# A change to a kernel

A Trainium2 kernel in raw Bass. Each change is traced through the code before it is run; then its result is given, and at the end why.

## The inputs

From the reference program:

~~~python
kernel_name = 'mk_flamingo_gated_d1_seqx_r8_a2ba96'
~~~

The reference program's inputs, by name, type and shape:

~~~text
x: float32 [4, 256, 256]
ctx_1024: float32 [4, 256, 128]
fside_BxSx2_0: float32 [4, 256, 2]
g_xattn: float32 [1]
g_ffn: float32 [1]
L0_xattn_Wq: float32 [256, 256]
L0_xattn_Wkv: float32 [128, 512]
L0_xattn_Wout: float32 [256, 256]
L0_xattn_bout: float32 [256]
L0_ffn_sw1: float32 [2, 256, 176]
L0_ffn_sb1: float32 [2, 176]
L0_ffn_sw2: float32 [2, 176, 256]
L0_ffn_sb2: float32 [2, 256]
L0_ffn_rw1: float32 [32, 256, 176]
L0_ffn_rb1: float32 [32, 176]
L0_ffn_rw2: float32 [32, 176, 256]
L0_ffn_rb2: float32 [32, 256]
L0_ffn_router_w: float32 [256, 32]
L0_ffn_router_b: float32 [32]
~~~

## The kernel

This version passes the check below. Parts that the changes do not touch are left out, as marked.

~~~python
from contextlib import ExitStack
import numpy as np
import concourse.bass as bass
from concourse import mybir
ALU = mybir.AluOpType
ACT = mybir.ActivationFunctionType
AX = mybir.AxisListType
F32 = mybir.dt.float32
F32R = mybir.dt.float32r
BF16 = mybir.dt.bfloat16
P = 128
WARM_UP, WARM_START = 14, 8
# ... lines 13 to 16 left out
):
    B, N, D = x.shape
    C = ctx.shape[2]
    HD = 8
    H = D // HD
    NT = B * N // P
    TB = N // P
    KD = D // P
    GH = 4
# ... lines 26 to 31 stand in the diff
    EPS = 1e-5
    NS, _, HID = sw1.shape
    NE = rw1.shape[0]
    TOPK = 6
    RT = NE * HID // P
    assert RT * P == NE * HID and HALF == BANK and C == P
# ... lines 38 to 43 stand in the diff
        def sb(name, shape, dt=F32, where=keep):
            return where.enter_context(nc.sbuf_tensor(name, shape, dt))
        def sem(name):
            return keep.enter_context(nc.semaphore(name))
        x_sb = sb("x_sb", [P, NT, D])
        gx = sb("gx", [P, 1])
        gf = sb("gf", [P, 1])
        ident = sb("ident", [P, P])
        ident_b = sb("ident_b", [P, P], BF16)
# ... lines 53 to 58 left out
        wout_sb = sb("wout_sb", [P, KD, D])
        bout_sb = sb("bout_sb", [P, D])
# ... lines 61 to 63 left out
        b1cols = sb("b1cols", [P, TILES])
        b1half = sb("b1half", [P, SHT])
        b2_sb = sb("b2_sb", [NE + NS, D])
        attn = sb("attn", [P, NT, D])
# ... lines 68 to 70 left out
        def sa(name, shape, dt=F32):
            return sb(name, shape, dt, early)
# ... lines 73 to 81 left out
        xn = sa("xn", [P, B, TB, D])
        xnT = sa("xnT", [P, B, TB, KD, P])
        ctxT = sa("ctxT", [P, NT, P])
        qk32 = [sa(f"qk32{i}", [P, 2, TB, D]) for i in range(2)]
        Qx = sa("Qx", [P, NT, H, HR], F32R)
        Kx = sa("Kx", [P, NT, H, HR], F32R)
# ... lines 88 to 98 stand in the diff
                  for v in probs]
        early.close()
        w1h = [sb(f"w1h{i}", [P, KD, P], F32R) for i in range(3)]
        w1l = [sb(f"w1l{i}", [P, KD, P], F32R) for i in range(3)]
        w2h = [sb(f"w2h{i}", [P, D], F32R) for i in range(3)]
        w2l = [sb(f"w2l{i}", [P, D], F32R) for i in range(3)]
        hot = sb("hot", [3 * NE, NE], BF16)
        owner = sb("owner", [3 * NE, RT * P], BF16)
# ... lines 107 to 112 left out
        xT32 = sb("xT32", [P, KD, TOK])
        xTh = sb("xTh", [P, KD, TOK], F32R)
        xTl = sb("xTl", [P, KD, TOK], F32R)
# ... lines 116 to 128 left out
        psum = keep.enter_context(nc.psum_tensor("psum", [P, 8, BANK], F32))
        banks = [psum[:, i, :] for i in range(8)]
        x_ld = [sem(f"x_ld{b}") for b in range(B)]
        w_ld = [sem(f"w_ld{c}") for c in range(2)]
        pos_ld, ctx_ld, wq_ld, wkv_ld, gate_ld, out_w_ld, bias_ld, b2_ld = (
            sem(n) for n in ("pos_ld", "ctx_ld", "wq_ld", "wkv_ld", "gate_ld", "out_w_ld", "bias_ld", "b2_ld"))
        ws_ld = sem("ws_ld")
# ... lines 136 to 142 stand in the diff
            sem(n) for n in ("ang_ok", "trig_ok", "xn_ok", "xT_mm", "xT_ok", "cT_mm", "cT_ok"))
        q_mm, kv_mm, rot_ok, qkv_read, hi_ok, lo_ok, v_ok = (
            sem(n) for n in ("q_mm", "kv_mm", "rot_ok", "qkv_read", "hi_ok", "lo_ok", "v_ok"))
        t_mm, t_ok, s_mm, s_max, mhi_ok, m_ok, t2_mm, q2_ok, st_mm, exp_ok, pv_mm, o_ok, ot_mm, rd_ok, norm_ok = (
# ... lines 147 to 169 stand in the diff
            return v.partition_broadcast(n)
        block = keep.enter_context(nc.Block())
        @block.sync
        def _(sp):
            for b in range(B):
                sp.dma_start(x_sb[:, TB * b:TB * b + TB, :], xf[:, TB * b:TB * b + TB, :]).then_inc(x_ld[b], 16)
            sp.dma_start(wq_sb[:, :, :], wq.rearrange("(k p) n -> p k n", p=P)).then_inc(wq_ld, 16)
            sp.dma_start(wkv_sb[:, :], wkv).then_inc(wkv_ld, 16)
            sp.dma_start(wout_sb[:, :, :], wout.rearrange("(k p) n -> p k n", p=P)).then_inc(out_w_ld, 16)
            sp.dma_start(rtw_sb[:, :, :], router_w.rearrange("(k p) n -> p k n", p=P)).then_inc(out_w_ld, 16)
            sp.dma_start(bout_sb[:, :], rows_to_partitions(bout, P)).then_inc(out_w_ld, 16)
            sp.dma_start(rtb_sb[:, :], rows_to_partitions(router_b, P)).then_inc(out_w_ld, 16)
            sp.dma_start(b2_sb[0:NE, :], rb2).then_inc(b2_ld, 16)
            sp.dma_start(b2_sb[NE:NE + NS, :], sb2).then_inc(b2_ld, 16)
            sp.wait_ge(b1_clear, 1)
            sp.dma_start(b1rows[0:RT, :], rb1.rearrange("e h -> (e h)").rearrange("(t p) -> t p", p=P)).then_inc(bias_ld, 16)
# ... lines 186 to 188 left out
            sp.dma_start(b1rows[SB_ROW + SFULL:TILES, 0:SREST],
                         sflat[SFULL * P:NS * HID].rearrange("(t p) -> t p", t=1)).then_inc(bias_ld, 16)
            sp.wait_ge(kd_clear, 1)
            for i in range(GROUPS):
                sp.wait_ge(t_ok, i + 1)
                if i >= 4:
                    sp.wait_ge(st_mm, 4 * (i - 3))
# ... lines 196 to 202 stand in the diff
            for c in range(2):
                e0, e1 = c * NE // 2, (c + 1) * NE // 2
                for k in range(KD):
                    sp.dma_start(w1d[:, k, e0:e1, :], w1v[:, k, e0:e1, :]).then_inc(w_ld[c], 16)
                t0, t1 = c * RT // 2, (c + 1) * RT // 2
                sp.dma_start(w2[:, t0:t1, :], w2v[:, t0:t1, :]).then_inc(w_ld[c], 16)
            for b in range(B):
                sp.wait_ge(res_ok, b + 1)
                sp.dma_start(of[:, TB * b:TB * b + TB, :], res[:, TB * b:TB * b + TB, :]).then_inc(stored, 16)
            sp.wait_ge(stored, 16 * B)
        @block.gpsimd
        def _(pool):
            steps = [0]
            def then(ins):
                steps[0] += 1
                ins.then_inc(pool_step, 1)
                pool.wait_ge(pool_step, steps[0])
            pool.memset(b1rows[:, :], 0.0).then_inc(b1_clear, 1)
            then(pool.memset(ident[:, :], 0.0))
            then(pool.affine_select(out=ident[:, :], in_=ident[:, :], compare_op=ALU.not_equal, fill=1.0,
                                    base=0, pattern=[[-1, P]], channel_multiplier=1))
            pool.tensor_copy(ident_b[:, :], ident[:, :]).then_inc(ident_ok, 1)
            pool.memset(Qx[:, :, :, R_MAX:HR].bitcast(F32), 0.0).then_inc(pads_ok, 1)
# ... lines 226 to 233 stand in the diff
                q32, k32 = (qk32[b % 2][:, n].rearrange("p t (h d) -> p t h d", d=HD) for n in range(2))
# ... lines 235 to 266 stand in the diff
                cols = slice(half * HALF, (half + 1) * HALF)
# ... lines 268 to 279 stand in the diff
                pool.wait_ge(w_ld[c], 16 * (KD + 1))
                with pool.Fori(c * RT // 4, (c + 1) * RT // 4) as it:
                    for j in range(2):
                        t = it * 2 + (SHT + j)
                        k = (SHT + j) % 2
                        r = it * 2 + j
                        src1 = w1[:, :, bass.ds(r * P, P)]
# ... lines 287 to 289 left out
                        pool.tensor_copy(w1h[k][:, :, :], src1).then_inc(ws_hi, 1)
                        pool.wait_ge(ws_hi, t * 2 + 1)
                        pool.nop().then_inc(pool_sync, 1)
                        pool.tensor_tensor(w1l[k][:, :, :], src1, w1h[k][:, :, :], ALU.subtract).then_inc(ws_ok, 1)
                        pool.wait_ge(y_mm, t - 1)
                        pool.nop().then_inc(pool_sync, 1)
                        pool.tensor_copy(w2h[k][:, :], src2).then_inc(ws_hi, 1)
                        pool.wait_ge(ws_hi, t * 2 + 2)
                        pool.nop().then_inc(pool_sync, 1)
                        pool.tensor_tensor(w2l[k][:, :], src2, w2h[k][:, :], ALU.subtract).then_inc(ws_ok, 1)
        @block.scalar
        def _(act):
            act.dma_start(pos_sb[:, :, :], pos.rearrange("b (t p) a -> p (b t) a", p=P)).then_inc(pos_ld, 16)
            act.dma_start(ctx_sb[:, :, :], ctx.rearrange("b (t p) c -> p (b t) c", p=P)).then_inc(ctx_ld, 16)
            act.dma_start(gx[:, :], rows_to_partitions(g_xattn, P)).then_inc(gate_ld, 16)
# ... lines 305 to 307 left out
            def square_root(n, tiles):
                act.wait_ge(veps_ok, n)
                act.activation(root[:, tiles], veps[:, tiles], ACT.Sqrt).then_inc(root_ok, 1)
            def evacuate(b):
                act.wait_ge(xT_mm, b + 1)
                act.activation(xnT[:, b], A_XT[b % 2].rearrange("p (t k q) -> p t k q", t=TB, k=KD), ACT.Copy).then_inc(xT_ok, 1)
            for c in range(2):
                act.wait_ge(cT_mm, c + 1)
                act.activation(ctxT[:, c * NT // 2:(c + 1) * NT // 2, :], A_CT[c].rearrange("p (t q) -> p t q", q=P),
                               ACT.Copy).then_inc(cT_ok, 1)
# ... lines 318 to 330 stand in the diff
                rows = slice(TB * b, TB * b + TB)
                q32, k32 = (qk32[b % 2][:, n].rearrange("p t (h d) -> p t h d", d=HD) for n in range(2))
                act.wait_ge(rot_ok, 2 * b + 1)
                act.activation(Kx[:, rows, :, 0:HD], k32, ACT.Copy).then_inc(hi_ok, 1)
                act.activation(Kx[:, rows, :, HD:2 * HD], k32, ACT.Copy)
                act.wait_ge(rot_ok, 2 * b + 2)
                act.activation(Qx[:, rows, :, 0:HD], q32, ACT.Copy).then_inc(hi_ok, 1)
                act.activation(Qx[:, rows, :, 2 * HD:3 * HD], q32, ACT.Copy).then_inc(qkv_read, 1)
# ... lines 339 to 342 left out
            for k in range(KD):
                act.dma_start(w1s[:, k, :].rearrange("p (e h) -> p e h", h=HID),
                              sw1.rearrange("e (k p) h -> p k e h", p=P)[:, k]).then_inc(ws_ld, 16)
            sflat2 = sw2.rearrange("e h n -> (e h) n")
            act.dma_start(w2s[:, 0:SFULL, :], sflat2[0:SFULL * P, :].rearrange("(t p) n -> p t n", p=P)).then_inc(ws_ld, 16)
            act.dma_start(w2s[0:SREST, SFULL, :], sflat2[SFULL * P:NS * HID, :]).then_inc(ws_ld, 16)
            for b in range(B):
# ... lines 350 to 355 left out
                if b == B - 2:
                    evacuate_t(1)
                    act.wait_ge(gate_ld, 32)
                    act.activation(gx[:, :], gx[:, :], ACT.Tanh).then_inc(act_step, 1)
                    act.activation(gf[:, :], gf[:, :], ACT.Tanh).then_inc(act_step, 1)
            def exponentials(g, n):
                kt, hp = n // 2, n % 2
                if n == 0 and g >= 2:
                    act.wait_ge(pv_mm, 2 * (g - 1))
                act.wait_ge(st_mm, 4 * g + n + 1)
                act.activation(probs[g % 2][:, kt, 2 * hp:2 * hp + 2, :],
                               ST_BANK[(4 * g + n) % 3][:, :].rearrange("p (h q) -> p h q", h=2),
# ... lines 368 to 395 stand in the diff
                    act.wait_ge(pj_mm, b - 1)
                act.activation(attnT[:, b % 2], C_AT.rearrange("p (t k q) -> p t k q", t=TB, k=KD), ACT.Copy).then_inc(aT_ok, 1)
# ... lines 398 to 404 stand in the diff
                cols = slice(TB * b * P, TB * (b + 1) * P)
                act.activation(xT32[:, :, cols].rearrange("p k (t q) -> p k t q", t=TB),
                               C_XT[b].rearrange("p (t k q) -> p k t q", t=TB, k=KD), ACT.Copy).then_inc(x2T_ok, 1)
            def second_rows_high(b):
                cols = slice(TB * b * P, TB * (b + 1) * P)
                act.wait_ge(x2T_ok, b + 1)
# ... lines 411 to 419 stand in the diff
            act.activation(lgT[:, :], C_RTT[:, 0:N], ACT.Copy).then_inc(lgT_ok, 1)
            second_rows_high(B - 1)
            act.wait_ge(sub_ok, 1)
            act.activation(pr[:, :, :], lg[:, :, :], ACT.Exp).then_inc(pexp_ok, 1)
            act.wait_ge(b1_ok, 2)
            def relu_static(u):
# ... lines 426 to 430 left out
                act.activation(hr[half][0:rows, :], H_BANK[half][0:rows, :], ACT.Relu,
                               bias=b1half[0:rows, t:t + 1], scale=1.0 / NS).then_inc(relu_ok, 1)
# ... lines 433 to 435 left out
                act.activation(hh[t % 2][0:rows, half * HALF:(half + 1) * HALF], hr[half][0:rows, :],
                               ACT.Copy).then_inc(hh_ok, 1)
            for u in range(2 * SHT):
                relu_static(u)
            for n, half in enumerate((1, 0)):
                act.wait_ge(gT_mm, n + 2)
                act.activation(gTf[:, half * HALF:(half + 1) * HALF], G_BANK[half][0:NE + NS, :],
                               ACT.Copy).then_inc(gTf_ok, 1)
            with act.Fori(0, RT // 2) as it:
                for j in range(2):
                    for half in range(2):
# ... lines 447 to 450 left out
                        act.activation(hr[half][:, :], H_BANK[half][:, :], ACT.Relu,
                                       bias=b1cols[:, bass.ds(it * 2 + j, 1)]).then_inc(relu_ok, 1)
# ... lines 453 to 456 left out
        def _(dve):
            steps = [0]
            def then(ins):
                steps[0] += 1
                ins.then_inc(dve_step, 1)
                dve.wait_ge(dve_step, steps[0])
# ... lines 463 to 487 left out
            def variances(first, n):
                rows = slice(first, first + n)
                for t in range(first, first + n):
                    ins = dve.bn_aggr(mv[:, t, :], stats[:, t, :])
                then(ins)
                dve.tensor_scalar(veps[:, rows], mv[:, rows, 1], EPS, None, ALU.add).then_inc(veps_ok, 1)
# ... lines 494 to 507 left out
            def multiply_turns(b, n, psum):
# ... lines 509 to 511 left out
                src = psum.rearrange("p t (h d) -> p t h d", d=HD)
                if b >= 2:
                    dve.wait_ge(rot_ok, 2 * (b - 1))
# ... lines 515 to 518 left out
            def add_turns(b, n):
# ... lines 520 to 526 left out
                dve.tensor_tensor(pairs[2][:, :, 1], pairs[0][:, :, 1], pairs[1][:, :, 0], ALU.add).then_inc(rot_ok, 1)
# ... lines 528 to 536 left out
            dve.tensor_copy(cos8[:, :, :, :], trig[:, 1].unsqueeze(3).to_broadcast([P, NT, 4, 2]))
            dve.tensor_copy(sin8[:, :, :, 0], trig[:, 0])
            then(dve.tensor_scalar(sin8[:, :, :, 1], trig[:, 0], -1.0, None, ALU.mult))
            for b in range(B):
                dve.wait_ge(v_ok, TB * (b + 1))
# ... lines 542 to 552 stand in the diff
                    dve.wait_ge(m_ok, i - 1)
                dve.wait_ge(s_mm, 4 * i + n + 1)
# ... lines 555 to 604 stand in the diff
            residual(B - 1)
# ... lines 606 to 611 stand in the diff
                                  C_RT[:, t * P:(t + 1) * P].rearrange("p (b e) -> p b e", b=B),
                                  rtb_sb[:, :].unsqueeze(1).to_broadcast([P, B, NE]), ALU.add).then_inc(lg_ok, 1)
            def per_expert(v):
                return v.unsqueeze(2).to_broadcast([P, NT, NE])
            dve.wait_ge(lg_ok, TB)
            then(dve.tensor_reduce(red[:, 0], lg[:, :, :], AX.X, ALU.max))
            dve.tensor_tensor(lg[:, :, :], lg[:, :, :], per_expert(red[:, 0]), ALU.subtract).then_inc(sub_ok, 1)
# ... lines 619 to 653 left out
            with dve.Fori(0, RT // 2) as it:
                for j in range(2):
                    for half in range(2):
# ... lines 657 to 659 left out
                        cols = slice(half * HALF, (half + 1) * HALF)
# ... lines 661 to 682 left out
        def _(pe):
# ... lines 684 to 704 left out
            def keys_values(b):
# ... lines 706 to 709 left out
                for t in range(TB):
                    pe.matmul(A_KV[b % 2][:, t, :], ctxT[:, TB * b + t, :], wkv_sb[:, :], start=True, stop=True).then_inc(kv_mm, 1)
            def queries(b):
# ... lines 713 to 720 left out
                ins.then_inc(q_mm, 1)
# ... lines 722 to 733 left out
            def transposes(i):
                b, g = i // NG, i % NG
                if g == 0:
                    pe.wait_ge(qkv_read, b + 1)
# ... lines 738 to 748 stand in the diff
                qt, hp = n // 2, n % 2
                if n == 0:
                    pe.wait_ge(kd_ld[i % 4], 64 * (i // 4 + 1))
                    pe.wait_ge(t_ok, i + 1)
                if 4 * i + n >= 2:
# ... lines 754 to 768 stand in the diff
                if n == 0:
                    pe.wait_ge(q2_ok, i + 1)
                if 4 * i + n >= 3:
                    pe.wait_ge(exp_ok, 4 * i + n - 2)
                for h in range(2):
                    ins = pe.matmul(ST_BANK[(4 * i + n) % 3][:, h * N:(h + 1) * N],
                                    Kd[i % 4][:, 2 * hp + h, kt * P:(kt + 1) * P], QT[i % 2][:, :], start=True, stop=True)
                ins.then_inc(st_mm, 1)
# ... lines 777 to 795 stand in the diff
            transposes(0)
            queries(3)
            pe.wait_ge(bias_ld, 48)
            pe.wait_ge(xT_ok, 4)
            pe.transpose(A_B1[:, 0:TILES], b1rows[:, :], ident[0:TILES, 0:TILES]).then_inc(b1_mm, 1)
            transposes(1)
# ... lines 802 to 818 stand in the diff
                        ins = pe.transpose(C_AT[:, n:n + P], attn[:, TB * b + t, k * P:(k + 1) * P], ident[:, :])
                ins.then_inc(aT_mm, 1)
# ... lines 821 to 833 stand in the diff
                new, shifted, weighted = i < GROUPS, 0 <= i - 1 < GROUPS, 0 <= i - 2 < GROUPS
                if new:
                    scores(i, 0)
                    scores(i, 1)
# ... lines 838 to 854 stand in the diff
                if new:
                    scores(i, 3)
                if weighted:
                    values(i - 2, 1)
# ... lines 859 to 869 stand in the diff
                pe.wait_ge(xn2_ok, TB * (b + 1))
                for t in range(TB):
                    for k in range(KD):
                        n = (t * KD + k) * P
                        ins = pe.transpose(C_XT[b][:, n:n + P], xn2[:, b, t, k * P:(k + 1) * P], ident[:, :])
                ins.then_inc(x2T_mm, 1)
            def router_scores(b):
                pe.wait_ge(x2T_ok, b + 1)
# ... lines 878 to 881 left out
            def hidden(t, k2, rows, halves=(0, 1), r=None):
                for half in halves:
                    u = t * 2 + half
                    if not isinstance(t, int) or t:
                        pe.wait_ge(relu_ok, u - 1)
                        pe.wait_ge(hl_ok, u - 1)
                    pe.wait_ge(ws_ok, t * 2 + 1)
                    cols = slice(half * HALF, (half + 1) * HALF)
# ... lines 890 to 899 stand in the diff
                    if r is not None:
                        if isinstance(r, int) and r == 0 and half == 0:
                            pe.wait_ge(gTf_ok, 2)
                        pe.matmul(G_BANK[half], owner[:, bass.ds(r * P, P)], gT3[:, cols],
                                  start=True, stop=True).then_inc(g_mm, 1)
            def result(t, k2, rows, halves=(0, 1), first=False, last=False):
                pe.wait_ge(ws_ok, t * 2 + 2)
                for half in halves:
                    pe.wait_ge(hl_ok, t * 2 + half + 1)
                    cols = slice(half * HALF, (half + 1) * HALF)
# ... lines 910 to 925 left out
            ins.then_inc(rt_mm, 1)
            hidden(0, 0, P, halves=(1,))
            pe.wait_ge(lg_ok, TB)
            for t in range(SHT - 1):
                hidden(t + 1, t + 1, P if t + 1 < SFULL else SREST)
                result(t, t, P, first=(t == 0)).then_inc(y_mm, 1)
# ... lines 932 to 936 left out
            for t in range(NT):
                ins = pe.transpose(G_BANK[0].bitcast(BF16)[0:3 * NE, t * P:(t + 1) * P],
                                   gparts[:, t].rearrange("p a e -> p (a e)"), ident_b[:, :])
            ins.then_inc(gT_mm, 1)
            gates_transposed(1)
# ... lines 942 to 948 stand in the diff
                for half in range(2):
                    pe.matmul(Y_BANK[2 * k + half], b2_sb[:, k * P:(k + 1) * P],
                              gTf[:, half * HALF:(half + 1) * HALF], start=False, stop=False, skip_group_check=True)
            with pe.Fori(0, RT // 2 - 1) as it:
                for j in range(2):
                    t = it * 2 + (SHT + j)
                    hidden(t + 1, (SHT + j + 1) % 2, P, r=it * 2 + (j + 1))
                    result(t, (SHT + j) % 2, P).then_inc(y_mm, 1)
            hidden(TILES - 1, (TILES - 1) % 2, P, r=RT - 1)
            for half in range(2):
                result(TILES - 2, (TILES - 2) % 2, P, halves=(half,))
                result(TILES - 1, (TILES - 1) % 2, P, halves=(half,), last=True).then_inc(y_done, 1)
# ... lines 961 to 990 left out
~~~

## The check

Each version is built for the chip and then run in the instruction-level simulator with its race detector on. The run must end, and the outputs must be finite and agree with the reference within bounds. A version can fail by a data race, a semaphore race, a deadlock, NaN or inf, wrong values, a read of memory that it has not written, or a refusal by the build. The simulator fills memory that was never written with NaN and refuses most reads of bytes that still belong to an earlier tile.

## Change 1, to the kernel above

~~~diff
--- before.py
+++ after.py
@@ -26,6 +26,8 @@
     HR = P // GH
     NG = H // GH
     GROUPS = B * NG
+    PAIRS = GROUPS // 2
+    SLOT = HR // 2
     TOK = B * N
     HALF = TOK // 2
     SCALE = float(1.0 / np.sqrt(np.float32(HD)))
@@ -38,6 +40,7 @@
     SFULL, SREST = divmod(NS * HID, P)
     SHT = SFULL + 1
     TILES = SHT + RT
+    OWNERS = 2
     SB_ROW = RT
     R_MAX = 3 * HD
     with ExitStack() as keep:
@@ -88,11 +91,13 @@
         Vx = sa("Vx", [P, NT, H, HR])
         QK = [sa(f"QK{i}", [P, 2, N], F32R) for i in range(4)]
         Kd = [sa(f"Kd{i}", [P, GH, N], F32R) for i in range(4)]
+        Mx = [sa(f"Mx{i}", [P, TB, GH, HR], BF16) for i in range(2)]
         QT = [sa(f"QT{i}", [P, N], F32R) for i in range(2)]
         nmax = [sa(f"nmax{i}", [P, TB, GH]) for i in range(2)]
         probs = [sa(f"probs{i}", [P, TB, GH, N]) for i in range(2)]
         oT = [sa(f"oT{i}", [P, N]) for i in range(2)]
-        rden = [sa(f"rden{i}", [P, TB, GH]) for i in range(2)]
+        rden = [sa(f"rden{i}", [P, TB, 2, GH]) for i in range(2)]
+        Vpairs = Vx[:, :, :, :].rearrange("p n (m s h) r -> p n m s h r", s=2, h=GH)
         attnT = Vx[:, 3].rearrange("p h r -> p (h r)").rearrange("p (b t k q) -> p b t k q", b=2, t=TB, k=KD)
         xn2 = Vx[:, 4:6].rearrange("p a h r -> p (a h r)").rearrange("p (b t d) -> p b t d", b=B, t=TB)
         turned = [v[:, :, :, :].rearrange("p t h n -> p (t h n)").rearrange("p (n s t c) -> p n s t c", n=2, s=2, t=TB)
@@ -136,7 +141,7 @@
         warm, turn_mul = sem("warm"), sem("turn_mul")
         lgT_mm, lgT_ok = sem("lgT_mm"), sem("lgT_ok")
         b1_clear, ident_ok, pads_ok, pool_step = sem("b1_clear"), sem("ident_ok"), sem("pads_ok"), sem("pool_step")
-        kd_clear, v_pads_ok = sem("kd_clear"), sem("v_pads_ok")
+        kd_clear, v_pads_ok, m_clear = sem("kd_clear"), sem("v_pads_ok"), sem("m_clear")
         dve_step, act_step = sem("dve_step"), sem("act_step")
         veps_ok, root_ok = sem("veps_ok"), sem("root_ok")
         ang_ok, trig_ok, xn_ok, xT_mm, xT_ok, cT_mm, cT_ok = (
@@ -147,23 +152,28 @@
             sem(n) for n in ("t_mm", "t_ok", "s_mm", "s_max", "mhi_ok", "m_ok", "t2_mm", "q2_ok",
                              "st_mm", "exp_ok", "pv_mm", "o_ok", "ot_mm", "rd_ok", "norm_ok"))
         kd_ld = [sem(f"kd_ld{i}") for i in range(4)]
-        aT_mm, aT_ok, pj_mm, xn2_ok, x2T_mm, x2T_ok, rt_mm, lg_ok, xl_ok, pj_ok, xb_ok = (
-            sem(n) for n in ("aT_mm", "aT_ok", "pj_mm", "xn2_ok", "x2T_mm", "x2T_ok", "rt_mm", "lg_ok", "xl_ok", "pj_ok", "xb_ok"))
+        aT_mm, aT_ok, pj_mm, xn2_ok, x2T_mm, x2T_ok, rt_mm, lg_ok, pj_ok, xb_ok = (
+            sem(n) for n in ("aT_mm", "aT_ok", "pj_mm", "xn2_ok", "x2T_mm", "x2T_ok", "rt_mm", "lg_ok", "pj_ok", "xb_ok"))
         b1_mm, b1_ok, sub_ok, pexp_ok, gates_ok, gparts_ok, gT_mm, gTf_ok, gT3_ok, owner_ok = (
             sem(n) for n in ("b1_mm", "b1_ok", "sub_ok", "pexp_ok", "gates_ok", "gparts_ok", "gT_mm", "gTf_ok", "gT3_ok", "owner_ok"))
         half_ok, ws_hi, ws_ok, h_mm, g_mm, relu_ok, hg_ok, hh_ok, hl_ok, y_mm, act_sync, pool_sync = (
             sem(n) for n in ("half_ok", "ws_hi", "ws_ok", "h_mm", "g_mm", "relu_ok", "hg_ok", "hh_ok", "hl_ok", "y_mm", "act_sync", "pool_sync"))
         y_done, yb_mm, res_ok, stored = (sem(n) for n in ("y_done", "yb_mm", "res_ok", "stored"))
         xh_ok = [sem(f"xh_ok{half}") for half in range(2)]
+        xl_ok = [sem(f"xl_ok{half}") for half in range(2)]
         yT_ok = [sem(f"yT_ok{half}") for half in range(2)]
         A_CT, A_XT, A_Q, A_B1 = banks[0:2], banks[6:8], banks[0:2], banks[7]
         A_KV = [psum[:, 2:4, :], psum[:, 4:6, :]]
         S_BANK, ST_BANK, O_BANK, T_BANK, T2_BANK = banks[0:2], banks[2:5], banks[5], banks[6], banks[7]
-        C_AT, C_PJ = T_BANK, [T_BANK, banks[0], banks[1], banks[0]]
+        T2_M = T2_BANK.bitcast(BF16)[:, 0:N]
+        C_AT, C_PJ = T_BANK, T_BANK
         C_XT, C_RTT, C_RT = [banks[2], banks[3], banks[7], T_BANK], banks[1], banks[2]
         Y_BANK = banks[0:4]
         H_BANK, G_BANK = banks[4:6], banks[6:8]
         E_BANK = banks[4:8]
+        ATTN_STEPS = [GROUPS - 5, GROUPS - 3, GROUPS - 1]
+        PROJ_STEPS = [GROUPS - 4, GROUPS - 2, GROUPS - 1]
+        RESIDUAL_STEPS = [GROUPS - 4, GROUPS - 2, GROUPS - 1]
         xf = x.rearrange("b (t p) d -> p (b t) d", p=P)
         of = out.rearrange("b (t p) d -> p (b t) d", p=P)
         def rows_to_partitions(v, n):
@@ -196,7 +206,7 @@
                 for j in range(GH):
                     sp.dma_start(Kd[i % 4][HR * j:HR * j + HR, j, :].bitcast(F32),
                                  QK[i % 4][HR * j:HR * j + HR, 1, :].bitcast(F32)).then_inc(kd_ld[i % 4], 16)
-            sp.wait_ge(norm_ok, GROUPS)
+            sp.wait_ge(norm_ok, PAIRS)
             w1v = rw1.rearrange("e (k p) h -> p k e h", p=P)
             w1d = w1[:, :, :].rearrange("p k (e h) -> p k e h", h=HID)
             w2v = rw2.rearrange("e h n -> (e h) n").rearrange("(t p) n -> p t n", p=P)
@@ -226,8 +236,14 @@
             for i in range(4):
                 last = pool.memset(Kd[i][:, :, :].bitcast(F32), 0.0)
             last.then_inc(kd_clear, 1)
-            pool.memset(Vx[:, :, :, HD + 1:HR], 0.0).then_inc(v_pads_ok, 1)
-            pool.memset(Vx[:, :, :, HD:HD + 1], 1.0).then_inc(v_pads_ok, 1)
+            pool.memset(Mx[0][:, :, :, :], 0.0)
+            pool.memset(Mx[1][:, :, :, :], 0.0).then_inc(m_clear, 1)
+            Vp = Vx[:, :, :, :].rearrange("p n (m s h) r -> p (n m) s h r", s=2, h=GH)
+            pool.memset(Vp[:, :, 0, :, HD:HD + 1], 1.0)
+            pool.memset(Vp[:, :, 0, :, HD + 1:HR], 0.0)
+            pool.memset(Vp[:, :, 1, :, 0:SLOT], 0.0)
+            pool.memset(Vp[:, :, 1, :, SLOT + HD:SLOT + HD + 1], 1.0)
+            pool.memset(Vp[:, :, 1, :, SLOT + HD + 1:HR], 0.0).then_inc(v_pads_ok, 1)
             for b in range(B):
                 pool.wait_ge(hi_ok, 2 * b + 1)
                 rows = slice(TB * b, TB * b + TB)
@@ -235,32 +251,52 @@
                 pool.tensor_tensor(Kx[:, rows, :, 2 * HD:3 * HD], k32, Kx[:, rows, :, 0:HD], ALU.subtract).then_inc(lo_ok, 1)
                 pool.wait_ge(hi_ok, 2 * b + 2)
                 pool.tensor_tensor(Qx[:, rows, :, HD:2 * HD], q32, Qx[:, rows, :, 0:HD], ALU.subtract).then_inc(lo_ok, 1)
-            pool.wait_ge(act_step, 2)
-            pool.wait_ge(out_w_ld, 64)
-            then(pool.tensor_scalar(bout_sb[:, :], bout_sb[:, :], gx[:, 0:1], None, ALU.mult))
-            pool.wait_ge(xn_ok, NT)
-            pool.tensor_tensor(x_sb[:, :, :], x_sb[:, :, :], bout_sb[:, :].unsqueeze(1).to_broadcast([P, NT, D]),
-                               ALU.add).then_inc(xb_ok, 1)
-            pool.wait_ge(q_mm, B)
-            pool.wait_ge(kv_mm, NT)
-            pool.wait_ge(rot_ok, 2 * B)
-            then(pool.memset(hot[:, :], 0.0))
-            for part in range(3):
-                then(pool.affine_select(out=hot[:, :], in_=hot[:, :], compare_op=ALU.not_equal, fill=1.0,
-                                        base=-NE * part, pattern=[[-1, NE]], channel_multiplier=1))
-            pool.tensor_copy(owner[:, :].rearrange("p (e h) -> p e h", h=HID),
-                             hot[:, :].unsqueeze(2).to_broadcast([3 * NE, NE, HID])).then_inc(owner_ok, 1)
-            pool.wait_ge(ws_ld, 16 * (KD + 2))
-            for t in range(SHT):
+            def maxima(g):
+                if g >= 2:
+                    pool.wait_ge(t2_mm, g - 1)
+                pool.wait_ge(s_max, 4 * g + 4)
+                pool.tensor_copy(Mx[g % 2][:, :, :, R_MAX], nmax[g % 2][:, :, :]).then_inc(mhi_ok, 1)
+                pool.wait_ge(mhi_ok, g + 1)
+                pool.tensor_tensor(Mx[g % 2][:, :, :, R_MAX + 1], nmax[g % 2][:, :, :], Mx[g % 2][:, :, :, R_MAX],
+                                   ALU.subtract).then_inc(m_ok, 1)
+            def residual_with_bias(n):
+                if n == 0:
+                    pool.wait_ge(act_step, 2)
+                    pool.wait_ge(out_w_ld, 64)
+                    then(pool.tensor_scalar(bout_sb[:, :], bout_sb[:, :], gx[:, 0:1], None, ALU.mult))
+                    pool.wait_ge(xn_ok, NT)
+                pool.tensor_tensor(x_sb[:, n, :], x_sb[:, n, :], bout_sb[:, :], ALU.add).then_inc(xb_ok, 1)
+            def owners(part):
+                if part == 0:
+                    pool.wait_ge(q_mm, B)
+                    pool.wait_ge(kv_mm, NT)
+                    pool.wait_ge(rot_ok, 2 * B)
+                    then(pool.memset(hot[:, :], 0.0))
+                    for n in range(3):
+                        then(pool.affine_select(out=hot[:, :], in_=hot[:, :], compare_op=ALU.not_equal, fill=1.0,
+                                                base=-NE * n, pattern=[[-1, NE]], channel_multiplier=1))
+                e = slice(part * OWNERS, (part + 1) * OWNERS)
+                pool.tensor_copy(owner[:, :].rearrange("p (e h) -> p e h", h=HID)[:, e, :],
+                                 hot[:, e].unsqueeze(2).to_broadcast([3 * NE, OWNERS, HID])).then_inc(owner_ok, 1)
+            def shared_weights(t):
+                if t == 0:
+                    pool.wait_ge(ws_ld, 16 * (KD + 2))
                 rows = P if t < SFULL else SREST
                 src1 = w1s[:, :, P * t:P * t + rows]
                 src2 = w2s[0:rows, t, :]
                 pool.tensor_copy(w1h[t][:, :, 0:rows], src1).then_inc(ws_hi, 1)
-                pool.wait_ge(ws_hi, 2 * t + 1)
-                pool.tensor_tensor(w1l[t][:, :, 0:rows], src1, w1h[t][:, :, 0:rows], ALU.subtract).then_inc(ws_ok, 1)
                 pool.tensor_copy(w2h[t][0:rows, :], src2).then_inc(ws_hi, 1)
                 pool.wait_ge(ws_hi, 2 * t + 2)
+                pool.tensor_tensor(w1l[t][:, :, 0:rows], src1, w1h[t][:, :, 0:rows], ALU.subtract).then_inc(ws_ok, 1)
                 pool.tensor_tensor(w2l[t][0:rows, :], src2, w2h[t][0:rows, :], ALU.subtract).then_inc(ws_ok, 1)
+            for g in range(GROUPS):
+                maxima(g)
+                if g < NT:
+                    residual_with_bias(g)
+                elif g < NT + NE // OWNERS:
+                    owners(g - NT)
+                elif g < NT + NE // OWNERS + SHT:
+                    shared_weights(g - NT - NE // OWNERS)
             def shared_low_part(u):
                 t, half = u // 2, u % 2
                 rows = P if t < SFULL else SREST
@@ -268,12 +304,13 @@
                 pool.wait_ge(hh_ok, u + 1)
                 pool.tensor_tensor(hl[t % 2][0:rows, cols], hr[half][0:rows, :], hh[t % 2][0:rows, cols],
                                    ALU.subtract).then_inc(hl_ok, 1)
-            pool.wait_ge(norm_ok, GROUPS)
+            pool.wait_ge(norm_ok, PAIRS)
             pool.memset(gates[:, :, NE:NE + NS], 1.0 / NS).then_inc(half_ok, 1)
             for b in range(B):
                 cols = slice(TB * b * P, TB * (b + 1) * P)
-                pool.wait_ge(xh_ok[b // (B // 2)], b % (B // 2) + 1)
-                pool.tensor_tensor(xTl[:, :, cols], xT32[:, :, cols], xTh[:, :, cols], ALU.subtract).then_inc(xl_ok, 1)
+                if b != 1:
+                    pool.wait_ge(xh_ok[b // (B // 2)], b % (B // 2) + 1)
+                    pool.tensor_tensor(xTl[:, :, cols], xT32[:, :, cols], xTh[:, :, cols], ALU.subtract).then_inc(xl_ok[b // (B // 2)], 1)
             for u in range(2 * SHT):
                 shared_low_part(u)
             for c in range(2):
@@ -318,13 +355,15 @@
             square_root(1, slice(0, NT))
             def read_values(b):
                 act.wait_ge(kv_mm, TB * (b + 1))
-                for t in range(TB):
-                    act.activation(Vx[:, TB * b + t, :, 0:HD], A_KV[b % 2][:, t, D:2 * D].rearrange("p (h d) -> p h d", d=HD),
+                for second in range(2):
+                    act.activation(Vpairs[:, TB * b:TB * b + TB, :, second, :, SLOT * second:SLOT * second + HD],
+                                   A_KV[b % 2][:, :, D:2 * D].rearrange("p t (m s h d) -> p t m s h d", s=2, h=GH, d=HD)[:, :, :, second],
                                    ACT.Copy).then_inc(v_ok, 1)
             def evacuate_t(i):
                 act.wait_ge(t_mm, i + 1)
                 if i >= 4:
                     act.wait_ge(s_mm, 4 * (i - 3))
+                    act.wait_ge(q2_ok, i - 3)
                     act.wait_ge(kd_ld[i % 4], 64 * (i // 4))
                 act.activation(QK[i % 4][:, :, :], T_BANK[:, :].rearrange("p (a n) -> p a n", a=2), ACT.Copy).then_inc(t_ok, 1)
             def high_parts(b):
@@ -368,28 +407,24 @@
                                ACT.Exp, scale=SCALE).then_inc(exp_ok, 1)
             def step(i):
                 g = i - 1
-                if 0 <= g < GROUPS:
-                    act.wait_ge(t2_mm, g + 1)
-                    if g >= 2:
-                        act.wait_ge(st_mm, 4 * (g - 1))
-                    act.activation(QT[g % 2][:, :], T2_BANK[:, 0:N], ACT.Copy).then_inc(q2_ok, 1)
                 if i + 2 < GROUPS:
                     evacuate_t(i + 2)
-                elif i < GROUPS:
-                    transposed_attention(i + 2 - GROUPS)
                 if 0 <= g < GROUPS:
                     exponentials(g, 0)
                     exponentials(g, 1)
-                if 0 <= i - 2 < GROUPS:
+                p = (i - 3) // 2
+                if i % 2 and 0 <= p < PAIRS:
                     act.wait_ge(pv_mm, 2 * (i - 1))
-                    if i - 2 >= 2:
-                        act.wait_ge(ot_mm, i - 3)
-                    act.activation(oT[i % 2][:, :], O_BANK[:, 0:N], ACT.Copy).then_inc(o_ok, 1)
+                    if p >= 2:
+                        act.wait_ge(ot_mm, p - 1)
+                    act.activation(oT[p % 2][:, :], O_BANK[:, 0:N], ACT.Copy).then_inc(o_ok, 1)
+                if i == ATTN_STEPS[2]:
+                    transposed_attention(2)
                 if 0 <= g < GROUPS:
                     exponentials(g, 2)
                     exponentials(g, 3)
-                if i == GROUPS:
-                    transposed_attention(2)
+                if i in ATTN_STEPS[0:2]:
+                    transposed_attention(ATTN_STEPS.index(i))
             def transposed_attention(b):
                 act.wait_ge(aT_mm, b + 1)
                 if b >= 2:
@@ -398,7 +433,7 @@
             for i in range(GROUPS + 3):
                 step(i)
             square_root(2, slice(0, NT - TB))
-            act.wait_ge(norm_ok, GROUPS)
+            act.wait_ge(norm_ok, PAIRS)
             transposed_attention(B - 1)
             def second_rows(b):
                 act.wait_ge(x2T_mm, b + 1)
@@ -411,9 +446,9 @@
                 act.activation(xTh[:, :, cols], xT32[:, :, cols], ACT.Copy).then_inc(xh_ok[b // (B // 2)], 1)
             for b in range(B - 1):
                 second_rows(b)
+            square_root(3, slice(NT - TB, NT))
             second_rows_high(0)
             second_rows_high(1)
-            square_root(3, slice(NT - TB, NT))
             second_rows_high(2)
             second_rows(B - 1)
             act.wait_ge(lgT_mm, B)
@@ -542,11 +577,12 @@
                 multiply_turns(b, 1, A_KV[b % 2][:, :, 0:D])
                 dve.wait_ge(q_mm, b + 1)
                 multiply_turns(b, 0, A_Q[b % 2].rearrange("p (t n) -> p t n", t=TB))
+                if b == B - 1:
+                    dve.wait_ge(b1_mm, 1)
+                    dve.tensor_copy(b1cols[:, :], A_B1[:, 0:TILES]).then_inc(b1_ok, 1)
+                    dve.tensor_scalar(b1half[:, :], A_B1[:, SB_ROW:TILES], 1.0 / NS, None, ALU.mult).then_inc(b1_ok, 1)
                 add_turns(b, 1)
                 add_turns(b, 0)
-            dve.wait_ge(b1_mm, 1)
-            dve.tensor_copy(b1cols[:, :], A_B1[:, 0:TILES]).then_inc(b1_ok, 1)
-            dve.tensor_scalar(b1half[:, :], A_B1[:, SB_ROW:TILES], 1.0 / NS, None, ALU.mult).then_inc(b1_ok, 1)
             def row_max(i, n):
                 qt, hp = n // 2, n % 2
                 if n == 0 and i >= 2:
@@ -555,50 +591,52 @@
                 dve.tensor_reduce(nmax[i % 2][:, qt, 2 * hp:2 * hp + 2],
                                   S_BANK[n % 2][:, :].rearrange("p (h k) -> p h k", h=2),
                                   AX.X, ALU.max, negate=True).then_inc(s_max, 1)
-            def normalise(i):
-                b, g = i // NG, i % NG
-                o = T2_BANK[:, 0:TB * P].rearrange("p (t h c) -> p t h c", t=TB, h=GH)
-                if i >= 2:
-                    dve.wait_ge(norm_ok, i - 1)
-                dve.wait_ge(ot_mm, i + 1)
-                dve.reciprocal(rden[i % 2][:, :, :], o[:, :, :, HD]).then_inc(rd_ok, 1)
-                dve.wait_ge(rd_ok, i + 1)
-                dst = attn[:, TB * b:TB * b + TB, GH * HD * g:GH * HD * (g + 1)].rearrange("p t (h d) -> p t h d", d=HD)
-                dve.tensor_tensor(dst, o[:, :, :, 0:HD],
-                                  rden[i % 2][:, :, :].unsqueeze(3).to_broadcast([P, TB, GH, HD]),
-                                  ALU.mult).then_inc(norm_ok, 1)
+            def normalise(p):
+                b, g = p // (NG // 2), p % (NG // 2)
+                o = T2_BANK[:, 0:TB * P].rearrange("p (t h s c) -> p t s h c", t=TB, s=2, c=SLOT)
+                if p >= 2:
+                    dve.wait_ge(norm_ok, p - 1)
+                dve.wait_ge(ot_mm, p + 1)
+                dve.reciprocal(rden[p % 2][:, :, :, :], o[:, :, :, :, HD]).then_inc(rd_ok, 1)
+                dve.wait_ge(rd_ok, p + 1)
+                for second in range(2):
+                    first = GH * HD * (2 * g + second)
+                    dst = attn[:, TB * b:TB * b + TB, first:first + GH * HD].rearrange("p t (h d) -> p t h d", d=HD)
+                    ins = dve.tensor_tensor(dst, o[:, :, second, :, 0:HD],
+                                            rden[p % 2][:, :, second].unsqueeze(3).to_broadcast([P, TB, GH, HD]), ALU.mult)
+                ins.then_inc(norm_ok, 1)
+            def queries_with_max(g):
+                if g >= 2:
+                    dve.wait_ge(st_mm, 4 * (g - 1))
+                dve.wait_ge(t2_mm, g + 1)
+                dve.tensor_tensor(QT[g % 2][:, :], T2_M, QK[g % 4][:, 0, :], ALU.add).then_inc(q2_ok, 1)
             def residual(b):
                 rows = slice(TB * b, TB * b + TB)
+                if b == 0:
+                    dve.wait_ge(act_step, 2)
+                    dve.wait_ge(xb_ok, NT)
                 dve.wait_ge(pj_mm, b + 1)
-                dve.scalar_tensor_tensor(out=x_sb[:, rows, :], in0=C_PJ[b].rearrange("p (t n) -> p t n", t=TB),
+                dve.scalar_tensor_tensor(out=x_sb[:, rows, :], in0=C_PJ.rearrange("p (t n) -> p t n", t=TB),
                                          scalar=gx[:, 0:1], in1=x_sb[:, rows, :],
                                          op0=ALU.mult, op1=ALU.add).then_inc(pj_ok, 1)
                 dve.wait_ge(pj_ok, b + 1)
                 then(statistics(TB * b, TB))
             for i in range(GROUPS + 3):
-                if i == GROUPS:
-                    dve.wait_ge(act_step, 2)
-                    dve.wait_ge(xb_ok, 1)
-                if i == GROUPS + 2:
-                    residual(2)
-                    variances(0, NT - TB)
                 if i < GROUPS:
                     row_max(i, 0)
                     row_max(i, 1)
+                if 0 <= i - 1 < GROUPS:
+                    queries_with_max(i - 1)
+                if i < GROUPS:
                     row_max(i, 2)
-                if 0 <= i - 3:
-                    normalise(i - 3)
+                if i >= 4 and i % 2 == 0:
+                    normalise((i - 4) // 2)
                 if i < GROUPS:
                     row_max(i, 3)
-                    b, g = i // NG, i % NG
-                    dst = Qx[:, TB * b:TB * b + TB, GH * g:GH * g + GH, :]
-                    dve.wait_ge(s_max, 4 * i + 4)
-                    dve.tensor_copy(dst[:, :, :, R_MAX], nmax[i % 2][:, :, :]).then_inc(mhi_ok, 1)
-                    dve.wait_ge(mhi_ok, i + 1)
-                    dve.tensor_tensor(dst[:, :, :, R_MAX + 1], nmax[i % 2][:, :, :], dst[:, :, :, R_MAX],
-                                      ALU.subtract).then_inc(m_ok, 1)
-                elif i < GROUPS + 2:
-                    residual(i - GROUPS)
+                if i in RESIDUAL_STEPS:
+                    residual(RESIDUAL_STEPS.index(i))
+                if i == RESIDUAL_STEPS[-1]:
+                    variances(0, NT - TB)
             inverse_deviations(0, NT - TB)
             for b in range(B - 1):
                 normalise_rows(b, xn2[:, b], xn2_ok)
@@ -606,6 +644,9 @@
             variances(NT - TB, TB)
             inverse_deviations(NT - TB, TB)
             normalise_rows(B - 1, xn2[:, B - 1], xn2_ok)
+            cols = slice(TB * P, 2 * TB * P)
+            dve.wait_ge(xh_ok[0], 2)
+            dve.tensor_tensor(xTl[:, :, cols], xT32[:, :, cols], xTh[:, :, cols], ALU.subtract).then_inc(xl_ok[0], 1)
             dve.wait_ge(rt_mm, 1)
             for t in range(TB):
                 dve.tensor_tensor(lg[:, :, :].rearrange("p (b t) e -> p b t e", t=TB)[:, :, t],
@@ -738,11 +779,16 @@
                     pe.wait_ge(lo_ok, 2 * (b + 1))
                 if i:
                     pe.wait_ge(t_ok, i)
+                for b_done, step in enumerate(ATTN_STEPS):
+                    if i - 2 == step + 1:
+                        pe.wait_ge(aT_ok, b_done + 1)
+                for b_done, step in enumerate(PROJ_STEPS):
+                    if i - 2 == step + 1:
+                        pe.wait_ge(pj_ok, b_done + 1)
                 for a, src in enumerate((Qx, Kx)):
                     for t in range(TB):
                         n = (a * TB + t) * P
-                        ins = pe.transpose(T_BANK[:, n:n + P],
-                                           src[:, TB * b + t, GH * g:GH * g + GH, :].rearrange("p h r -> p (h r)").bitcast(F32),
+                        ins = pe.transpose(T_BANK[:, n:n + P], src[:, TB * b + t, GH * g:GH * g + GH, :].rearrange("p h r -> p (h r)").bitcast(F32),
                                            ident[:, :])
                 ins.then_inc(t_mm, 1)
             def scores(i, n):
@@ -754,15 +800,15 @@
                     pe.wait_ge(s_max, 4 * i + n - 1)
                 pe.matmul(S_BANK[n % 2], QK[i % 4][:, 0, qt * P:(qt + 1) * P], Kd[i % 4][:, 2 * hp:2 * hp + 2, :],
                           start=True, stop=True).then_inc(s_mm, 1)
-            def transposes_with_max(i):
-                b, g = i // NG, i % NG
+            def transposed_max(i):
                 pe.wait_ge(m_ok, i + 1)
-                if i >= 3:
-                    pe.wait_ge(norm_ok, i - 2)
+                if i >= 1:
+                    pe.wait_ge(q2_ok, i)
+                if i >= 4:
+                    pe.wait_ge(norm_ok, (i - 2) // 2)
                 for t in range(TB):
-                    ins = pe.transpose(T2_BANK[:, t * P:(t + 1) * P],
-                                       Qx[:, TB * b + t, GH * g:GH * g + GH, :].rearrange("p h r -> p (h r)").bitcast(F32),
-                                       ident[:, :])
+                    ins = pe.transpose(T2_M[:, t * P:(t + 1) * P], Mx[i % 2][:, t].rearrange("p h r -> p (h r)"),
+                                       ident_b[:, :])
                 ins.then_inc(t2_mm, 1)
             def shifted_scores(i, n):
                 kt, hp = n // 2, n % 2
@@ -777,19 +823,21 @@
             def values(i, kt):
                 b, g = i // NG, i % NG
                 pe.wait_ge(exp_ok, 4 * i + 2 * (kt + 1))
-                if kt == 0 and i:
-                    pe.wait_ge(o_ok, i)
+                second = i % 2
+                if kt == 0 and not second and i:
+                    pe.wait_ge(o_ok, i // 2)
                 for h in range(GH):
-                    ins = pe.matmul(O_BANK[HR * h:HR * h + HR, 0:N], Vx[:, TB * b + kt, GH * g + h, :],
-                                    probs[i % 2][:, kt, h, :], start=(kt == 0), stop=(kt == TB - 1))
+                    ins = pe.matmul(O_BANK[HR * h:HR * h + HR, 0:N], Vx[:, TB * b + kt, GH * g + h, :], probs[i % 2][:, kt, h, :],
+                                    start=(kt == 0 and not second), stop=(kt == TB - 1 and bool(second)),
+                                    skip_group_check=True)
                 ins.then_inc(pv_mm, 1)
-            def outputs(i):
-                pe.wait_ge(o_ok, i + 1)
-                pe.wait_ge(q2_ok, min(i + 3, GROUPS))
-                if i:
-                    pe.wait_ge(norm_ok, i)
+            def outputs(p):
+                pe.wait_ge(o_ok, p + 1)
+                pe.wait_ge(q2_ok, min(2 * p + 4, GROUPS))
+                if p:
+                    pe.wait_ge(norm_ok, p)
                 for t in range(TB):
-                    ins = pe.transpose(T2_BANK[:, t * P:(t + 1) * P], oT[i % 2][:, t * P:(t + 1) * P], ident[:, :])
+                    ins = pe.transpose(T2_BANK[:, t * P:(t + 1) * P], oT[p % 2][:, t * P:(t + 1) * P], ident[:, :])
                 ins.then_inc(ot_mm, 1)
             pe.wait_ge(pads_ok, 2)
             pe.wait_ge(xT_ok, 3)
@@ -802,17 +850,16 @@
             pe.wait_ge(turn_mul, 2 * (B - 1))
             pe.wait_ge(v_ok, TB * (B - 1))
             keep_warm(WARM_START, A_KV[0][:, 0], 2)
-            pe.wait_ge(v_pads_ok, 2)
+            pe.wait_ge(v_pads_ok, 1)
+            pe.wait_ge(m_clear, 1)
             pe.wait_ge(turn_mul, 2 * B)
             pe.wait_ge(v_ok, NT)
             pe.wait_ge(b1_ok, 2)
             def attention_transposed(b):
-                pe.wait_ge(norm_ok, NG * (b + 1))
-                pe.wait_ge(t_ok, GROUPS)
+                pe.wait_ge(norm_ok, NG // 2 * (b + 1))
+                pe.wait_ge(t_ok, min(ATTN_STEPS[b] + 3, GROUPS) if b < B - 1 else GROUPS)
                 if b:
-                    pe.wait_ge(aT_ok, b)
-                if b >= 2:
-                    pe.wait_ge(pj_ok, 1)
+                    pe.wait_ge(pj_ok, b)
                 for t in range(TB):
                     for k in range(KD):
                         n = (t * KD + k) * P
@@ -821,13 +868,11 @@
             def output_projection(b):
                 pe.wait_ge(out_w_ld, 64)
                 pe.wait_ge(aT_ok, b + 1)
-                if b:
-                    pe.wait_ge(s_max, 4 * GROUPS)
-                if b == B - 1:
-                    pe.wait_ge(pj_ok, b - 1)
+                if b < B - 1:
+                    pe.wait_ge(t_ok, min(PROJ_STEPS[b] + 3, GROUPS))
                 for t in range(TB):
                     for k in range(KD):
-                        ins = pe.matmul(C_PJ[b][:, t * D:(t + 1) * D], attnT[:, b % 2, t, k, :], wout_sb[:, k, :],
+                        ins = pe.matmul(C_PJ[:, t * D:(t + 1) * D], attnT[:, b % 2, t, k, :], wout_sb[:, k, :],
                                         start=(k == 0), stop=(k == KD - 1))
                 ins.then_inc(pj_mm, 1)
             for i in range(GROUPS + 3):
@@ -838,17 +883,17 @@
                 if weighted:
                     values(i - 2, 0)
                 if shifted:
-                    transposes_with_max(i - 1)
+                    transposed_max(i - 1)
                 if i + 2 < GROUPS:
                     transposes(i + 2)
-                elif new:
-                    attention_transposed(i + 2 - GROUPS)
-                elif i - GROUPS < 2:
-                    output_projection(i - GROUPS + 1)
+                elif i == PROJ_STEPS[1]:
+                    output_projection(1)
+                elif i == ATTN_STEPS[2]:
+                    attention_transposed(2)
                 if new:
                     scores(i, 2)
-                if i >= 3:
-                    outputs(i - 3)
+                if i >= 4 and i % 2 == 0:
+                    outputs((i - 4) // 2)
                 if shifted:
                     shifted_scores(i - 1, 0)
                     shifted_scores(i - 1, 1)
@@ -859,11 +904,10 @@
                 if shifted:
                     shifted_scores(i - 1, 2)
                     shifted_scores(i - 1, 3)
-                if i == GROUPS - 1:
-                    pe.wait_ge(aT_ok, 2)
-                    output_projection(0)
-                if i == GROUPS:
-                    attention_transposed(2)
+                if i in ATTN_STEPS[0:2]:
+                    attention_transposed(ATTN_STEPS.index(i))
+                if i in (PROJ_STEPS[0], PROJ_STEPS[2]):
+                    output_projection(PROJ_STEPS.index(i))
             attention_transposed(B - 1)
             output_projection(B - 1)
             def second_rows_transposed(b):
@@ -890,10 +934,7 @@
                     parts = [(w, v, k) for w, v in ((w1h, xTh), (w1l, xTh), (w1h, xTl)) for k in range(KD)]
                     for n, (w, v, k) in enumerate(parts):
                         if isinstance(t, int) and t == 0 and n in (0, 2 * KD):
-                            if n:
-                                pe.wait_ge(xl_ok, B // 2 * (half + 1))
-                            else:
-                                pe.wait_ge(xh_ok[half], B // 2)
+                            pe.wait_ge((xl_ok if n else xh_ok)[half], B // 2)
                         ins = pe.matmul(H_BANK[half][0:rows, :], w[k2][:, k, 0:rows], v[:, k, cols],
                                         start=(n == 0), stop=(n == len(parts) - 1))
                     ins.then_inc(h_mm, 1)
@@ -942,7 +983,7 @@
             result(SHT - 1, SHT - 1, SREST).then_inc(y_mm, 1)
             pe.wait_ge(gT3_ok, 1)
             gates_transposed(0)
-            pe.wait_ge(owner_ok, 1)
+            pe.wait_ge(owner_ok, NE // OWNERS)
             hidden(SHT, SHT % 2, P, r=0)
             pe.wait_ge(b2_ld, 32)
             for k in range(KD):
~~~

### Trace

**1. Hunks.**
- Constants: PAIRS, SLOT, OWNERS. The shapes imply B=4, N=256, TB=2, D=256, KD=2, H=32, NG=8, GROUPS=32, PAIRS=16, SLOT=16.
- SBUF: `Mx` (bf16, 512 B × 2), wider `rden`, view `Vpairs`.
- Semaphores: `m_clear` added, `xl_ok` split. C_PJ becomes T_BANK; `T2_M` is added, with ATTN [27,29,31] and PROJ/RESIDUAL [28,30,31].
- SP: norm_ok target is PAIRS.
- Pool: Mx and Vx pads; maxima; bias, owners and shared weights spread over the groups; subtraction b=1 skipped.
- ACT: read_values by parity, evacuate_t wait, no QT copy, paired oT, square_root(3) earlier.
- DVE: b1 copies earlier, paired normalise, QT add, residuals inside the loop, one xTl part.
- PE: bf16 max transposes, accumulation over pairs, T_BANK schedule, owner_ok and xl_ok targets.

**2. V layout.** Heads are 8m+4s+h. ACT writes columns 0:8 for s=0 and 16:24 for s=1. Pool fills 8, 9:32 for s=0 and 0:16, 24, 25:32 for s=1. Each 32-wide row is covered once. The last memset increments v_pads_ok, and PE waits for 1. v_ok still gets two increments per batch, and both kv_mm increments precede them.

**3. Is the read_values operand legal?** Out is [P,2,4,4,8] with free steps 1024,256,32,1; the first two merge. In has steps 512,64,8,1; the last two merge. Each is four free dims, or three merged. The Trainium skill describes a 4-D tensor layout with channels counted separately, so this fits unless ACT's form is narrower, which the skill does not say. It remains a risk. The source spans two PSUM banks, and reading several is allowed.

**4. Pair accumulation.** Group 2p, kt=0 uses start=True in each of four quadrants; the next three passes use start=False. The Trainium skill on PSUM says `first_mm` clears only the written quadrant of the bank, so the four head blocks do not disturb each other. Group 2p adds zero to rows 16:25, and group 2p+1 adds zero to rows 0:16. Denominators sit at rows 8 and 24. The o view `(t h s c)` with c=16 reads index 8 for both. Destinations 32·(2g+second) match the heads.

**5. O_BANK and oT.** i=2: values(2,0) waits o_ok 1. ACT step 3, p=0, waits pv_mm 4, i.e. groups 0 and 1. Last: i=33, p=15, pv_mm 64. oT reuse waits ot_mm p-1. Could ACT step 3 block PE before values(1,1)? That needs exp_ok 8, already given at ACT step 2, and scores(3,3) needs s_max 14 from DVE. No cycle.

**6. Maxima.** Qx pads stay zero, so QK rows 24 and 25 are zero. T2_M has values only there, since Mx is cleared elsewhere. The sum therefore gives the old operand, and an error in the max cancels between numerator and denominator. Kx's ones lie in unprinted, unchanged lines. The bf16 transpose uses bf16 input, `ident_b` and output; PE writes even, contiguous runs. DVE takes one PSUM input and one SBUF input, so the one-PSUM-input rule holds. ident_ok is attached to the ident_b copy.

**7. Mx and nmax reuse.** maxima(g) waits t2_mm g-1, which covers transposed_max(g-2). row_max(i,0) waits m_ok i-1, after Pool read that nmax slot. Are the Mx clears ordered before Pool's column writes? PE waits m_clear before scores in its loop, and s_max 4g+4 follows those scores, so a semaphore chain exists. The high-to-low read waits mhi_ok g+1.

**8. T2_BANK.** outputs(p) at step 2p+4 waits q2_ok 2p+4, so transposed_max(2p+3) has been read. The next, index 2p+4, waits norm_ok (2p+2)/2=p+1; index 2p+5 gives p+1 too. p=14 and 15 wait q2_ok 32, reached at step 32. Index 3 runs at step 4 before outputs(0). Between maxima, q2_ok i guards. Closed for first, middle and last.

**9. QK and QT.** evacuate_t(i) waits s_mm 4(i-3), q2_ok i-3 and kd_ld, covering all three readers. QT's write waits st_mm 4(g-1). At ACT step j the q2_ok target j-1 comes from DVE step j-1, whose st_mm needs lie further back; no loop forms.

**10. T_BANK at the end.**
- Step 27: transposes(29), then attention 0 waits t_ok 30.
- Step 28: transposes(30) waits aT_ok 1; projection 0 waits t_ok 31.
- Step 29: transposes(31) waits pj_ok 1; attention 1 waits t_ok 32 and pj_ok 1.
- Step 30: projection 1 waits aT_ok 2.
- Step 31: attention 2 waits pj_ok 2; projection 2 waits aT_ok 3.
- Tail: attention 3 waits norm_ok 16 and pj_ok 3; projection 3 waits aT_ok 4.

ACT runs transposed_attention at the end of 27 and 29 and in the middle of 31; its pv_mm 60 there comes from values(29,1), before PE's projection 2. DVE's residuals at 28, 30, 31 need pj_mm 1, 2, 3, each reachable. attnT occupies Vx row 3 (batch 1), finished before step 27. Its slot 0 rewrite waits pj_mm 1.

**11. Pool's interleaving.** g 0..7 gives xb_ok 8, as residual(0) waits. owners gives NE/2 increments. 3·NE ≤ 128 bounds NE at 42, and three slots imply SHT=3, so 8+21+3=32 groups suffice. ws_ld needs 64, issued by ACT earlier. w1h and owner alias early tensors, but Mx was inserted after them, and these writes now come later. ws_hi and ws_ok totals are unchanged; both subtractions follow ws_hi 2t+2.

**12. Moved b1 and square_root(3).** b1_mm follows queries(3) and transposes(0), neither needing batch 3's rotation. square_root(3) waits veps_ok 3, which needs projection 3, after aT_ok 4; no second_rows_high is required. No deadlock there.

**13. xTl.** xl_ok[0] gets one increment from Pool and one from DVE; PE waits for both. xl_ok[1] gets two from Pool. DVE waits xh_ok[0] 2, incremented by ACT before it needs rt_mm results.

**14. SP and release.** norm_ok 16 comes after the final normalise, which depends on every exponential, value and output; the overwritten early tensors are then dead. SBUF growth is about 1 KB plus rden; the total cannot be formed.

**15. Weighing.** No fault was found. The riskiest access is the bf16 T2_M half of bank 7 shared with fp32 outputs, closed by `pe.wait_ge(norm_ok, (i - 2) // 2)` and the q2_ok wait in outputs. The remaining doubt is the build's view of the four-free-dim activation. The forecast is a pass.

Verdict before the run: it passes the check (chance of passing: 80 in 100).

### Result

The version passed the check.

## Why change 1 passed

A near version deadlocked:

~~~text
DeadlockException: Deadlock detected!
simulate(): machine quiescent with 28 timeline(s) still parked — deadlock:
  core 0 I-1241: parked on SemWait { wait: SyncWait { sync_type: semaphore, id: 163, ant_name: Some("aT_mm"), wait_mode: sem_ge_imm, wait_value: Some(3), wait_reg: None }, receive_overhead_ns: 4 }
  core 0 I-1968: parked on SemWait { wait: SyncWait { sync_type: semaphore, id: 165, ant_name: Some("pj_mm"), wait_mode: sem_ge_imm, wait_value: Some(2), wait_reg: None }, receive_overhead_ns: 7 }
[cut]
~~~

From that version to this one:

~~~diff
--- before.py
+++ after.py
@@ -172,5 +172,5 @@
         H_BANK, G_BANK = banks[4:6], banks[6:8]
         E_BANK = banks[4:8]
-        ATTN_STEPS = [GROUPS - 5, GROUPS - 3, GROUPS - 2]
+        ATTN_STEPS = [GROUPS - 5, GROUPS - 3, GROUPS - 1]
         PROJ_STEPS = [GROUPS - 4, GROUPS - 2, GROUPS - 1]
         RESIDUAL_STEPS = [GROUPS - 4, GROUPS - 2, GROUPS - 1]
@@ -419,8 +419,10 @@
                         act.wait_ge(ot_mm, p - 1)
                     act.activation(oT[p % 2][:, :], O_BANK[:, 0:N], ACT.Copy).then_inc(o_ok, 1)
+                if i == ATTN_STEPS[2]:
+                    transposed_attention(2)
                 if 0 <= g < GROUPS:
                     exponentials(g, 2)
                     exponentials(g, 3)
-                if i in ATTN_STEPS:
+                if i in ATTN_STEPS[0:2]:
                     transposed_attention(ATTN_STEPS.index(i))
             def transposed_attention(b):
@@ -885,4 +887,8 @@
                 if i + 2 < GROUPS:
                     transposes(i + 2)
+                elif i == PROJ_STEPS[1]:
+                    output_projection(1)
+                elif i == ATTN_STEPS[2]:
+                    attention_transposed(2)
                 if new:
                     scores(i, 2)
@@ -899,7 +905,7 @@
                     shifted_scores(i - 1, 2)
                     shifted_scores(i - 1, 3)
-                if i in ATTN_STEPS:
+                if i in ATTN_STEPS[0:2]:
                     attention_transposed(ATTN_STEPS.index(i))
-                if i in PROJ_STEPS:
+                if i in (PROJ_STEPS[0], PROJ_STEPS[2]):
                     output_projection(PROJ_STEPS.index(i))
             attention_transposed(B - 1)
~~~

The easiest place to break was the end schedule of T_BANK, which attention transposes and output projections now share. `attention_transposed(2)` waits `pj_ok` 2. That increment comes from DVE's `residual(1)`, which waits `pj_mm` 2, and PE gives it in `output_projection(1)`. PE must therefore issue projection 1 first.

Here GROUPS is 32. PE runs `elif i == PROJ_STEPS[1]:` at step 30 and `elif i == ATTN_STEPS[2]:` at step 31, so the order holds. Projection 1's waits on ACT, `aT_ok` 2 and `t_ok` 32, are met at ACT's step 29.

The near version had `GROUPS - 2` as the third attention step, so both calls fell at the end of step 30, under `if i in ATTN_STEPS:` and then `if i in PROJ_STEPS:`. PE would stop at attention 2 for `pj_ok` 2, with projection 1 behind it in its own program. The message fits: one instruction is parked on `aT_mm` 3, likely ACT's `transposed_attention(2)`, and one on `pj_mm` 2, likely DVE's `residual(1)`. PE's own wait is in the cut part.

The rule comes from the code: a wait cannot be met if its increment depends, directly or through other engines, on an instruction placed after it on the engine that waits. The pass settles nothing about a chip.

The trace in hindsight. The forecast was right. Step 10 decided it: it sets projection 1 at step 30 and attention 2 at step 31 with `pj_ok` 2. It closed the residuals with only "each reachable" and never asked what would happen if both calls shared a step, which is the near version's cycle.

Step 15 is false in "bf16 T2_M half of bank 7": 256 bf16 elements are 512 of 2048 bytes, a quarter. It also ranked this bank riskiest, while the near version broke on T_BANK.

Step 6 is false in "gives the old operand": `Mx` is BF16 where `Qx` is F32R, so the two parts of the max are rounded differently, and only its next clause, that an error in the max cancels, carries the argument. It also rested on left-out lines for Kx's ones. Step 11 took SHT as 3 from the three slots. Step 14 could not form the space total. The result settles for the build and simulator that the activation of step 3 is accepted and that the kernel fits.

To carry over. When calls that share one PSUM bank are moved between loop steps, write out each engine's issue order for the last steps. Check that no wait's increment, followed through the other engines, depends on a call placed after that wait on the waiting engine.
